# A change to a kernel

A Trainium2 kernel in raw Bass. Each change is traced through the code before it is run; then its result is given, and at the end why.

## The inputs

From the reference program:

~~~python
kernel_name = 'mk_conv_attn_hybrid_d4_conv_nchw256_r2_570b21'
~~~

The reference program's inputs, by name, type and shape:

~~~text
x: float32 [4, 128, 32, 32]
L0_conv_Wq: float32 [128, 128]
L0_conv_Wk: float32 [128, 128]
L0_conv_Wv: float32 [128, 128]
L0_conv_bq: float32 [128]
L0_conv_bk: float32 [128]
L0_conv_bv: float32 [128]
L1_conv_dw_w: float32 [3, 128, 1, 3, 3]
L1_conv_dw_b: float32 [3, 128]
L1_conv_pw_w: float32 [3, 384, 128]
L1_conv_pw_b: float32 [3, 384]
L1_conv_pos_w: float32 [3, 128, 1, 3, 3]
L1_conv_pos_b: float32 [3, 128]
L1_conv_fusion_w: float32 [128, 384]
L1_conv_fusion_b: float32 [128]
L2_attn_WQ: float32 [128, 128]
L2_attn_WK: float32 [128, 128]
L2_attn_WV: float32 [128, 128]
L2_ffn_gate_w: float32 [128, 16]
L2_ffn_gate_b: float32 [16]
L2_ffn_w1: float32 [16, 128, 256]
L2_ffn_w2: float32 [16, 128, 256]
L2_ffn_w3: float32 [16, 256, 128]
L3_attn_edge_index: int32 [2, 32768]
L3_attn_edge_attr: float32 [32768, 3]
L3_attn_Wq: float32 [128, 128]
L3_attn_bq: float32 [128]
L3_attn_Wk: float32 [128, 128]
L3_attn_bk: float32 [128]
L3_attn_Wv: float32 [128, 128]
L3_attn_bv: float32 [128]
L3_attn_Wo: float32 [128, 128]
L3_attn_bo: float32 [128]
L3_attn_We: float32 [3, 8]
L3_attn_be: float32 [8]
L3_ffn_router_w: float32 [8, 128]
L3_ffn_w1: float32 [8, 128, 128]
L3_ffn_b1: float32 [8, 128]
L3_ffn_w2: float32 [8, 128, 128]
L3_ffn_b2: float32 [8, 128]
~~~

## The kernel

This version passes the check below. Parts that the changes do not touch are left out, as marked.

~~~python
import struct
from contextlib import ExitStack
import concourse.bass as bass
from concourse import mybir
F32 = mybir.dt.float32
BF16 = mybir.dt.bfloat16
U16 = mybir.dt.uint16
U32 = mybir.dt.uint32
I32 = mybir.dt.int32
ALU = mybir.AluOpType
ACT = mybir.ActivationFunctionType
AX = mybir.AxisListType
P = 128
B, C, H, W = 4, 128, 32, 32
N = H * W
TILES = B * N // P
HEADS, HD = 8, 16
# ... lines 18 to 31 left out
        for sem in self.sems:
# ... lines 33 to 36 left out
    def __init__(self, eng, sem, base=0):
        self.eng, self.sem, self.base, self.n = eng, sem, base, 0
# ... lines 39 to 42 left out
def hold(eng, sem, value, held):
    eng.wait_ge(sem, value)
    eng.sem_inc(held, 1)
# ... lines 46 to 53 left out
        self.nc, self.ctx, self.ins = nc, ctx, ins
# ... lines 55 to 63 left out
    def sb(self, name, shape, dt, ctx=None):
        return (ctx or self.ctx).enter_context(self.nc.sbuf_tensor(name, shape, dt))
    def psum(self, name, shape, ctx):
        return ctx.enter_context(self.nc.psum_tensor(f"{name}_bank", shape, F32))
    def sem(self, name, ctx):
        return ctx.semaphore(name)
# ... lines 70 to 87 left out
def group_norm(m, name, out_of, eps=1e-5):
    nc = m.nc
    with Stage(nc) as ctx:
        sb = lambda n, s, dt=F32: m.sb(f"{name}_{n}", s, dt, ctx)
# ... lines 92 to 105 left out
        def _(act):
            act.wait_ge(ready, 2)
            act.activation(tmp[:], rstd[:], ACT.Sqrt, bias=epsb[:]).then_inc(rooted, 1)
        @block.vector
        def _(dve):
# ... lines 111 to 119 left out
            step(dve.tensor_tensor(tmp[:], mv[:, :, 0], mv[:, :, 0], ALU.mult))
            step(dve.tensor_copy(moments[:, 0, :], mv[:, :, 0]))
            dve.tensor_tensor(moments[:, 1, :], mv[:, :, 1], tmp[:], ALU.add).then_inc(ready, 1)
            dve.wait_ge(summed, 1)
            step(dve.tensor_copy(flat(gm[:]), ps[:]))
            step(dve.tensor_tensor(tmp[:], gm[:, 0, :], gm[:, 0, :], ALU.mult))
# ... lines 126 to 128 left out
            for b in range(B):
                src, dst = out_of(b)
                last = dve.tensor_scalar(dst, src, gm[:, 0, b:b + 1], rstd[:, b:b + 1], ALU.subtract, ALU.mult)
            step(last)
def token_norm(m, name, keep=None, eps=1e-5):
    nc = m.nc
    G = 4
    with Stage(nc) as ctx:
        sb = lambda n, s, dt=F32: m.sb(f"{name}_{n}", s, dt, ctx)
        xn = keep if keep is not None else sb("xn", [P, TILES, C])
# ... lines 139 to 144 left out
        def _(dve):
# ... lines 146 to 155 left out
            for t in range(TILES):
                dve.tensor_scalar(xn[:, t, :], m.tt[:, t, :], mv[:, t, 0:1], rstd[:, t:t + 1], ALU.subtract, ALU.mult).then_inc(ready, 1)
        @block.scalar
        def _(act):
            act.wait_ge(ready, 1)
            act.activation(root[:], mv[:, :, 1], ACT.Sqrt, bias=epsb[:]).then_inc(rooted, 1)
# ... lines 162 to 174 left out
def one_head_attention(m, name, wq, wk, wv, bq, bk, bv, scale, causal, routed=None):
    nc = m.nc
    T = N // P
    with Stage(nc) as ctx:
        sb = lambda n, s, dt=F32: m.sb(f"{name}_{n}", s, dt, ctx)
# ... lines 180 to 267 left out
        def _(act):
            act.wait_ge(S["loaded"], 16 * (4 if causal else 6))
            def scale_out(b, t):
# ... lines 271 to 274 left out
                act.activation(out[t % 2][:], o_ps[:, 0:C], ACT.Copy, scale=inv[:, t:t + 1]).then_inc(S["scaled"], 1)
            with act.Fori(0, B) as b:
                act.wait_ge(S["qk_made"], b + 1)
                for i, to in enumerate((q, k)):
                    if causal:
                        act.activation(to[:], s_ps[i][:], ACT.Copy).then_inc(S["qk_kept"], 1)
                    else:
                        act.activation(to[:], s_ps[i][:], ACT.Identity, bias=bqk[:, i:i + 1]).then_inc(S["qk_kept"], 1)
                for t in range(T):
# ... lines 284 to 286 left out
                    if causal:
                        act.activation(prob[t % 2][:, 0:width(t)], s_ps[t % 2][:, 0:width(t)], ACT.Exp, bias=neg[:, t:t + 1], scale=scale).then_inc(S["exped"], 1)
                    else:
                        act.activation(prob[t % 2][:], s_ps[t % 2][:], ACT.Exp, bias=neg[:, t:t + 1], accum_out=rows[:, t:t + 1]).then_inc(S["exped"], 1)
# ... lines 291 to 296 left out
        def _(dve):
            dve.wait_ge(S["loaded"], 16 * (4 if causal else 6))
            def add_turned(b, t):
                dve.wait_ge(S["out_turned"], b * T + t + 1)
                tile = at(m.xc, b)[:, t * P:(t + 1) * P]
                dve.tensor_tensor(tile, r_ps[:, 0:P], tile, ALU.add).then_inc(S["added"], 1)
            PER = T * 4 if causal else 0
            with dve.Fori(0, B) as b:
# ... lines 305 to 309 left out
                else:
                    dve.tensor_tensor(v[:], t_ps[:], bvb[:].rearrange("p (o c) -> p o c", o=1).broadcast_to((P, T, C)), ALU.add).then_inc(S["v_kept"], 1)
                def maximum(t):
                    dve.wait_ge(S["scored"], b * T + t + 1)
                    if causal:
                        step(dve.tensor_reduce(neg[:, t:t + 1], s_ps[t % 2][:], AX.X, ALU.max))
                        dve.tensor_scalar(neg[:, t:t + 1], neg[:, t:t + 1], -scale, None, ALU.mult).then_inc(S["maxed"], 1)
                    else:
                        dve.tensor_reduce(neg[:, t:t + 1], s_ps[t % 2][:], AX.X, ALU.max, negate=True).then_inc(S["maxed"], 1)
                def add_output(t):
                    dve.wait_ge(S["mixed"], b * T + t + 1)
                    tile = at(m.xc, b)[:, t * C:(t + 1) * C]
                    dve.scalar_tensor_tensor(out=tile, in0=o_ps[:, 0:C], scalar=inv[:, t:t + 1], in1=tile, op0=ALU.mult,
                                             op1=ALU.add).then_inc(S["added"], 1)
                maximum(0)
                for t in range(T):
                    if causal:
                        dve.wait_ge(S["exped"], b * T + t + 1)
                        pr, n = prob[t % 2], width(t)
                        step(dve.tensor_tensor(pr[:, n - P:n], pr[:, n - P:n], tril[:], ALU.mult))
                        dve.scalar_tensor_tensor(out=pr[:, 0:n], in0=s_ps[t % 2][:, 0:n], scalar=0.0, in1=pr[:, 0:n], op0=ALU.not_equal,
                                                 op1=ALU.mult, accum_out=rows[:, t:t + 1]).then_inc(S["masked"], 1)
# ... lines 332 to 338 left out
                    if causal:
                        dve.wait_ge(S["masked"], b * T + t + 1)
                        step(dve.tensor_scalar(inv[:, t:t + 1], rows[:, t:t + 1], 1e-9, None, ALU.add))
# ... lines 342 to 354 left out
def turn_activations(m, name, out=None):
    nc = m.nc
    G = 4
    with Stage(nc) as ctx:
# ... lines 359 to 376 left out
        if out is not None:
# ... lines 378 to 393 left out
def many_heads_attention(m, name, n, scratch, out, scale, bias_parts=None):
# ... lines 395 to 397 left out
    KB = STACK + (3 if bias_parts is not None else 0)
# ... lines 399 to 410 left out
    with Stage(nc) as ctx:
        sb = lambda nm, s, dt=F32: m.sb(f"{name}_{nm}", s, dt, ctx)
# ... lines 413 to 432 left out
        held, held_pe, held_dve, norm_step = (m.sem(f"{name}_{x}", ctx) for x in ("held", "held_pe", "held_dve", "norm"))
# ... lines 434 to 468 left out
        def _(sp):
            sp.wait_ge(cleared, 2)
            if bias_parts is not None:
                for i in range(NBUF):
                    sp.dma_start(ks[STACK:KB, i, :], bias_parts.rearrange("l h n -> l (h n)")).then_inc(biased, 16)
            def load_qk(b, s, loaded):
                for parts, dram, slots in ((qs, scratch.q, Q_PART), (ks, scratch.k, K_PART)):
                    for slot, level in enumerate(slots):
                        to, src = parts[slot * HD:(slot + 1) * HD, b % NBUF, :], dram[b, level].rearrange("(g r) n -> r g n", r=HD)
                        if s is None:
                            to = to.rearrange("r (g n) -> r g n", g=8)
                        else:
                            to, src = to[:, 4 * s * n:4 * (s + 1) * n], src[:, 4 * s:4 * (s + 1), :]
                            if parts is qs:
# ... lines 483 to 519 left out
        def _(pe):
            if bias_parts is not None:
                pe.wait_ge(biased, 16 * NBUF)
            def wait(sem, value):
                if isinstance(value, int) and value <= 0:
                    return
                if TN < P:
                    hold(pe, sem, value, held_pe)
                else:
                    pe.wait_ge(sem, value)
            def emit(b, slots):
# ... lines 531 to 574 left out
                for k in range(slots):
# ... lines 576 to 579 left out
                    if of is not None:
# ... lines 581 to 584 left out
                    if at_ % T == T - 1 and turned is not None:
                        turn_maxima(turned, at_ // T)
                    if of is not None:
                        second_pass(of, place, (2, 3))
                    of, place = behind(b, k, LAG + 1)
                    if of is not None:
# ... lines 591 to 593 left out
        def _(pool):
            for rows in (qs, ks):
                pool.memset(rows[STACK:KM, :, :].rearrange("p b n -> p (b n)").bitcast(F32), TWO_ONES).then_inc(cleared, 1)
            if not whole:
                with pool.Fori(0, B) as b:
                    for s in range(2):
                        done = 2 * b + s + 1
                        half = out[:, s, bass.ds(b, 1), :].rearrange("p o n -> p (o n)")
                        hold(pool, kept, b * CPB + (s + 1) * NH, held)
                        pool.dma_start(sums_dram, out[HD:P:SLOT, s, bass.ds(b, 1), :].rearrange("p o n -> p (o n)")).then_inc(sums_out, 16)
                        hold(pool, sums_out, (rounds + done) * 16, held)
                        pool.dma_start(spread[:], sums_dram.rearrange("h (c q) -> (h c) q", q=SUMS)).then_inc(sums_in, 16)
                        hold(pool, inverted, done, held)
                        pool.dma_start(inverse_dram.rearrange("h (c q) -> (h c) q", q=SUMS), inverse[:]).then_inc(inverse_out, 16)
                        hold(pool, inverse_out, (rounds + done) * 16, held)
                        pool.dma_start(wide[s][:], inverse_dram.rearrange("h (o n) -> h o n", o=1).broadcast_to((4, SLOT, n))).then_inc(inverse_in, 16)
                        hold(pool, inverse_in, (rounds + done) * 16, held)
                        pool.tensor_tensor(half, half, wide[s][:], ALU.mult).then_inc(divided, 1)
                        hold(pool, divided, done, held)
        @block.scalar
        def _(act):
            def emit(b, slots):
                for k in range(slots):
                    of, place = behind(b, k, LAG)
                    if of is None:
                        continue
                    group = of * SLOTS + place
                    if not isinstance(group, int) or group >= 2:
                        act.wait_ge(mixed, group - 1)
                    for j in range(4):
                        act.wait_ge(scored, 4 * group + j + 1)
                        to = prob[(4 * (group if whole else place) + j) % 8]
                        act.activation(to[:], t_ps[score_bank(of, place, j)[0]][0:TN, 0:CH], ACT.Exp, scale=scale).then_inc(exped, 1)
            over_batches(act, emit)
        @block.vector
        def _(dve):
            def emit(b, slots):
                step = Chain(dve, dve_step, b * CPB * 3)
                done = first_use(b)
                uses = [0]
                def bank():
                    dve.wait_ge(first_made, done[0] + uses[0] + 1)
                    uses[0] += 1
                    return n_ps[(done[1] + uses[0] - 1) % 2]
                def maximum(u):
                    dve.tensor_reduce(mx[:, u % UC:u % UC + 1], bank()[0:TN, 0:n], AX.X, ALU.max, negate=True).then_inc(first_used, 1)
                def rows_of(c):
                    dve.wait_ge(first_used, done[0] + uses[0])
                    split_in_three(dve, step, mparts[:], mx[:], mrest[:]).then_inc(rows_ready, 1)
                    dve.wait_ge(rows_ready, b * CPB + c + 1)
                def keep_rows(of, c):
                    ps = bank()[:].bitcast(BF16)
                    dve.tensor_copy(mrows[(of * CPB + c if whole else c) % NROW][:].rearrange("a b c -> a (b c)"), ps[0:UC, 0:3 * TN]).then_inc(first_used, 1)
                    dve.wait_ge(first_used, done[0] + uses[0])
                    dve.sem_inc(rows_made, 1)
                def keep_output(of, c):
                    s, h = c // NH, c % NH
                    dve.wait_ge(mixed, of * SLOTS + (c + 1) * T)
                    to = out[:, s, bass.ds(of, 1), h * CH:(h + 1) * CH].rearrange("p o n -> p (o n)")
                    dve.tensor_copy(to, o_ps[:, 0:CH]).then_inc(kept, 1)
                def divide(of):
                    hold(dve, kept, (of + 1) * CPB, held_dve)
                    batch = out[:, :, of, :]
                    sums = wide[0][:].rearrange("p (s n) -> p s n", s=2)
                    normed = Chain(dve, norm_step, 4 * of)
                    for s in range(2):
                        last = dve.stream_shuffle(sums[:, s], batch[:, s], [HD + r % HD for r in range(SLOT)])
                        if s == 0:
                            normed(last)
                    hold(dve, norm_step, 4 * of + 1, held_dve)
                    normed(last)
                    normed(dve.reciprocal(wide[0][:], wide[0][:]))
                    normed(dve.tensor_tensor(batch, batch, sums, ALU.mult))
                def invert(of, s):
                    dve.wait_ge(sums_in, (rounds + 2 * of + s + 1) * 16)
                    dve.reciprocal(inverse[:], spread[:]).then_inc(inverted, 1)
                for k in range(slots):
                    if not over(b):
                        for u in range(R * k, R * (k + 1)):
                            maximum(u)
                    turned, place = behind(b, k, 1)
                    if place % T == T - 1 and turned is not None:
                        keep_rows(turned, place // T)
                    if not over(b) and k % T == T - 1:
                        rows_of(k // T)
                    of, place = behind(b, k, LAG + 1)
                    if of is not None and place % T == T - 1:
                        keep_output(of, place // T)
                        if whole and place == SLOTS - 1:
                            divide(of)
                    if not whole:
                        of, place = behind(b, k, LAG + 4)
                        if of is not None and place % (NH * T) == NH * T - 1:
                            invert(of, place // (NH * T))
            over_batches(dve, emit)
def head_inputs(m, name, n, scratch, wq, wk, wv, bq, bk, bv, k_scale=1.0, padded=None, taps=None):
    nc = m.nc
    TN, CH = min(P, n), min(512, n)
    T, NC = n // TN, n // CH
    with Stage(nc) as ctx:
        sb = lambda nm, s, dt=F32: m.sb(f"{name}_{nm}", s, dt, ctx)
        src, wqk, wvp, bqk, bvp = sb("src", [P, n]), sb("wqk", [P, 2, C]), sb("wvp", [P, 8, SLOT]), sb("bqk", [P, 2]), sb("bvp", [P, 8, SLOT])
# ... lines 696 to 702 stand in the diff
        qk_ps = [m.psum(f"{name}_p{i}", [P, 1024], ctx) for i in range(2)]
        v_ps = m.psum(f"{name}_v", [P, 2048], ctx)
        zeroed, loaded, staged, qk_made, v_made, qk_kept, taken, cast, left, split, stored = (
            m.sem(f"{name}_{z}", ctx) for z in ("zeroed", "loaded", "staged", "qk_made", "v_made", "qk_kept", "taken", "cast", "left", "split", "stored"))
        held = m.sem(f"{name}_held", ctx)
        block = ctx.enter_context(nc.Block())
        column = lambda a: a.rearrange("(c o) -> c o", o=1)
        @block.sync
        def _(sp):
            sp.dma_start(wqk[:, 0, :], wq).then_inc(loaded, 16)
            sp.dma_start(wqk[:, 1, :], wk).then_inc(loaded, 16)
            sp.dma_start(bqk[:, 0:1], column(bq)).then_inc(loaded, 16)
            sp.dma_start(bqk[:, 1:2], column(bk)).then_inc(loaded, 16)
            sp.wait_ge(zeroed, 2)
            sp.dma_start(wvp[:, :, 0:HD], wv.rearrange("c (h d) -> c h d", d=HD)).then_inc(loaded, 16)
            sp.dma_start(bvp[:, :, 0:HD], bv.rearrange("(o h d) -> o h d", o=1, d=HD).broadcast_to((P, HEADS, HD))).then_inc(loaded, 16)
            for b in range(B):
                sp.wait_ge(stored, b * 48 + 96)
                for i, dram in enumerate((scratch.q, scratch.k)):
                    sp.wait_ge(split, 2 * b + i + 1)
                    sp.dma_start(dram[b].rearrange("l p n -> p l n"), parts[i][:, b % 2, :].rearrange("p (l n) -> p l n", l=3)).then_inc(stored, 16)
                sp.wait_ge(taken, b + 2)
                sp.dma_start(scratch.v[b], v[:, b % 2, :].rearrange("p (t c) -> p t c", t=T)).then_inc(stored, 16)
            sp.wait_ge(stored, (B + 2) * 48)
        def part(b, i, level):
            return parts[i][:, bass.ds(b % 2, 1), level * n:(level + 1) * n].rearrange("p o n -> p (o n)")
        def window(b, i):
            batch = padded[:, bass.ds(b, 1), :, :].rearrange("p o y x -> p (o y) x")
            return batch[:, i // 3:i // 3 + size, i % 3:i % 3 + size]
        image = lambda t: t[:].rearrange("p (y x) -> p y x", x=size)
        @block.gpsimd
        def _(pool):
            pool.memset(wvp[:], 0.0).then_inc(zeroed, 1)
            pool.memset(bvp[:], 1.0).then_inc(zeroed, 1)
            if taps is not None:
                with pool.Fori(0, B) as b:
                    for i in range(1, SHARED):
# ... lines 740 to 757 stand in the diff
                    act.activation(part(b, i, 0), x[i][:], ACT.Copy).then_inc(cast, 1)
# ... lines 759 to 774 stand in the diff
                cast_batch(b, True)
            cast_batch(B - 1, False)
        @block.tensor
        def _(pe):
            pe.wait_ge(loaded, 96)
            with pe.Fori(0, B) as b:
                pe.wait_ge(staged, b + 1)
                pe.wait_ge(qk_kept, 2 * b + 2)
                for i in range(2):
                    for c in range(NC):
                        pe.matmul(qk_ps[i][:, c * CH:(c + 1) * CH], wqk[:, i, :], src[:, c * CH:(c + 1) * CH], start=True, stop=True).then_inc(qk_made, 1)
                pe.wait_ge(taken, b + 1)
                for t in range(T):
                    last = pe.matmul(v_ps[0:TN, t * 256:(t + 1) * 256], src[:, t * TN:(t + 1) * TN], wvp[:].rearrange("p h d -> p (h d)"), start=True, stop=True)
                last.then_inc(v_made, 1)
        @block.vector
        def _(dve):
            dve.wait_ge(loaded, 96)
            dve.sem_inc(taken, 1)
            dve.sem_inc(stored, 96)
            def convolve(b, i):
                weight = taps[:, 0, i:i + 1]
                if i == 0:
                    dve.tensor_scalar(image(sums), window(b, 0), weight, taps[:, 0, 9:10], ALU.mult, ALU.add).then_inc(tapped, 1)
                else:
                    dve.wait_ge(tapped, b * 8 + i)
                    dve.scalar_tensor_tensor(out=image(sums if i < 8 else src), in0=window(b, i), scalar=weight, in1=image(sums), op0=ALU.mult, op1=ALU.add).then_inc(tapped if i < 8 else staged, 1)
            def split_batch(b, further):
                def taps_of_next(*which):
                    if taps is not None and further:
                        for i in which:
                            if i == 8:
                                dve.wait_ge(v_made, b + 1)
                            convolve(b + 1, i)
                if taps is not None and further:
                    dve.wait_ge(staged, b + 1)
                if taps is not None:
# ... lines 812 to 818 stand in the diff
                    dve.wait_ge(qk_made, 2 * NC * b + NC * (i + 1))
                    if taps is not None:
                        dve.scalar_tensor_tensor(out=x[i][:], in0=qk_ps[i][:, 0:n], scalar=bqk[:, i:i + 1], in1=pos[:], op0=ALU.add, op1=ALU.add).then_inc(qk_kept, 1)
                    else:
                        dve.tensor_scalar(x[i][:], qk_ps[i][:, 0:n], bqk[:, i:i + 1], (1.0, k_scale)[i], ALU.add, ALU.mult).then_inc(qk_kept, 1)
                    taps_of_next(5 + i)
                dve.wait_ge(stored, b * 48 + 48)
                dve.wait_ge(v_made, b + 1)
                flat_bias = bvp[0:TN].rearrange("p h d -> p (h d)").rearrange("p (o c) -> p o c", o=1).broadcast_to((TN, T, 8 * SLOT))
                to = v[:, bass.ds(b % 2, 1), :].rearrange("p o (t c) -> p (o t) c", t=T)
                dve.tensor_tensor(to, v_ps[0:TN, 0:T * 256].rearrange("p (t c) -> p t c", c=256), flat_bias, ALU.add).then_inc(taken, 1)
                for i in range(2):
                    dve.wait_ge(cast, 4 * b + 1 + i)
                    dve.tensor_tensor(rest[i][:], x[i][:], part(b, i, 0), ALU.subtract).then_inc(left, 1)
                    taps_of_next(7 + i)
                for i in range(2):
                    dve.wait_ge(cast, 4 * b + 3 + i)
                    dve.tensor_tensor(part(b, i, 2), rest[i][:], part(b, i, 1), ALU.subtract).then_inc(split, 1)
            if taps is not None:
                for i in range(9):
                    convolve(0, i)
            with dve.Fori(0, B - 1) as b:
                split_batch(b, True)
            split_batch(B - 1, False)
class Picks:
    def __init__(self, m, ctx, name, n_experts):
        self.one_hot = [m.sb(f"{name}_pick{i}", [P, TILES, n_experts], F32, ctx) for i in range(2)]
        self.weight = m.sb(f"{name}_weight", [P, TILES, 2], F32, ctx)
        self.slots = [m.sb(f"{name}_slots{i}", [P, TILES], U32, ctx) for i in range(2)]
def route(m, name, n_experts, gate, gate_bias, picks, combine=None, combineT=None):
    nc = m.nc
    E = n_experts
    with Stage(nc) as ctx:
        sb = lambda nm, s, dt=F32: m.sb(f"{name}_{nm}", s, dt, ctx)
        gw, gb, logits, iota = sb("gw", [P, E]), sb("gb", [P, E]), sb("logits", [P, TILES, E]), sb("iota", [P, E])
        top, index, indexf = sb("top", [P, TILES, 8]), sb("index", [P, TILES, 8], U32), sb("indexf", [P, TILES, 2])
        gap, odds, weight = sb("gap", [P, TILES]), sb("odds", [P, TILES]), picks.weight
        ps = m.psum(f"{name}_ps", [P, TILES, E], ctx)
        dT_ps = [m.psum(f"{name}_d{i}", [P, 512], ctx) for i in range(2)] if combineT is not None else None
        loaded, made, counted, compared, exped, combined, turned, taken, dve_step = (
            m.sem(f"{name}_{x}", ctx) for x in ("loaded", "made", "counted", "compared", "exped", "combined", "turned", "taken", "dve"))
        block = ctx.enter_context(nc.Block())
        n_loads = 2 if gate_bias is not None else 1
        @block.sync
        def _(sp):
            sp.dma_start(gw[:], gate).then_inc(loaded, 16)
            if gate_bias is not None:
                sp.dma_start(gb[:], gate_bias.rearrange("(o e) -> o e", o=1).broadcast_to((P, E))).then_inc(loaded, 16)
        @block.gpsimd
        def _(pool):
            pool.iota(iota[:], pattern=[[1, E]], base=0, channel_multiplier=0, allow_small_or_imprecise_dtypes=True).then_inc(counted, 1)
        @block.tensor
        def _(pe):
            pe.wait_ge(loaded, 16 * n_loads)
            for t in range(TILES):
                last = pe.matmul(ps[:, t, :], m.xnT[:].rearrange("p b n -> p (b n)")[:, t * P:(t + 1) * P], gw[:], start=True, stop=True)
            last.then_inc(made, 1)
            if combineT is not None:
                pe.wait_ge(combined, 1)
                for g in range(TILES // 4):
                    if g >= 2:
                        pe.wait_ge(taken, g - 1)
                    for t in range(4):
                        last = pe.transpose(dT_ps[g % 2][0:E, t * P:(t + 1) * P], combine[:, 4 * g + t, :], m.ident[:])
                    last.then_inc(turned, 1)
        @block.scalar
        def _(act):
            act.wait_ge(compared, 1)
            act.activation(odds[:], gap[:], ACT.Exp).then_inc(exped, 1)
        @block.vector
        def _(dve):
            step = Chain(dve, dve_step)
            dve.wait_ge(made, 1)
            if gate_bias is not None:
                step(dve.tensor_tensor(logits[:], ps[:], gb[:].rearrange("p (o e) -> p o e", o=1).broadcast_to((P, TILES, E)), ALU.add))
            else:
                step(dve.tensor_copy(logits[:], ps[:]))
            for t in range(TILES):
                last = dve.max(top[:, t, :], logits[:, t, :])
            step(last)
            for t in range(TILES):
                last = dve.max_index(index[:, t, :], top[:, t, :], logits[:, t, :])
# ... lines 901 to 904 left out
            step(dve.tensor_scalar(weight[:, :, 1], odds[:], 1.0, None, ALU.add))
            step(dve.reciprocal(weight[:, :, 0], weight[:, :, 1]))
            step(dve.tensor_tensor(weight[:, :, 1], weight[:, :, 0], odds[:], ALU.mult))
# ... lines 908 to 911 left out
            if combine is not None:
                for i, to in enumerate(picks.one_hot):
                    step(dve.tensor_tensor(to[:], to[:], weight[:, :, i:i + 1].broadcast_to((P, TILES, E)), ALU.mult))
                dve.tensor_tensor(combine[:], picks.one_hot[0][:], picks.one_hot[1][:], ALU.add).then_inc(combined, 1)
            if combineT is not None:
# ... lines 917 to 928 left out
def clear_routed(sp, pool, routed, zeros, zeroed, cleared):
    if pool is not None:
        pool.memset(zeros[:], 0.0).then_inc(zeroed, 1)
    if sp is not None:
# ... lines 933 to 937 left out
def edge_bias(m, name, ctx, targets, attributes, we, be, bias_parts):
# ... lines 939 to 942 left out
    sb = lambda nm, s, dt=F32: m.sb(f"{name}_{nm}", s, dt, ctx)
# ... lines 944 to 946 left out
    place, miss, best, found, index = sb("place", [P, CHUNKS, KEYS]), sb("miss", [P, CHUNKS, KEYS]), sb("best", [P, KEYS]), sb("found", [P, KEYS]), sb("index", [P, KEYS], U32)
    rows, rowsT, wb = sb("rows", [P, KEYS, 4]), sb("rowsT", [4, N]), sb("wb", [4, HEADS])
    bias, rest, parts = sb("bias", [HEADS, N]), sb("rest", [HEADS, N]), sb("parts", [HEADS, 3, N], BF16)
# ... lines 950 to 978 left out
    def vector(dve):
# ... lines 980 to 982 left out
        step(dve.tensor_scalar(c_[:], a[:], 0.0, float(N), ALU.is_lt, ALU.mult))
        step(dve.tensor_tensor(a[:], a[:], c_[:], ALU.add))
        step(dve.tensor_scalar(c_[:], a[:], 0.0, float(2 * N), ALU.is_lt, ALU.mult))
# ... lines 986 to 997 left out
        step(dve.tensor_scalar(miss[:], place[:], float(CHUNK), float(2 * EDGES), ALU.is_ge, ALU.mult))
        for i in range(CHUNKS):
            last = dve.scalar_tensor_tensor(out=place[:, i, :], in0=place[:, i, :], scalar=float(i * CHUNK), in1=miss[:, i, :], op0=ALU.add, op1=ALU.add)
# ... lines 1001 to 1007 left out
        dve.tensor_tensor(rows[:], rows[:], found[:].rearrange("p (k o) -> p k o", o=1).broadcast_to((P, KEYS, 4)), ALU.mult).then_inc(masked, 1)
# ... lines 1009 to 1011 left out
        step(dve.tensor_copy(bias[:], b_ps[0:HEADS, :]))
        split_in_three(dve, step, parts[:], bias[:], rest[:]).then_inc(split, 1)
# ... lines 1014 to 1033 left out
def dispatch_tokens(m, name, picks, routed, xn, weights, beside):
    nc = m.nc
    E = picks.one_hot[0].shape[2]
    with Stage(nc) as ctx:
        beside_sync, beside_prepare, beside_gpsimd, beside_vector, beside_tensor = beside(ctx)
        weights_loaded = m.sem(f"{name}_weights_loaded", ctx)
        sb = lambda nm, s, dt=F32: m.sb(f"{name}_{nm}", s, dt, ctx)
        before, ones = sb("before", [P, P]), sb("ones", [P, P])
# ... lines 1042 to 1075 left out
        def _(dve):
            step = Chain(dve, dve_step)
            dve.tensor_tensor(both[:], picks.one_hot[0][:], picks.one_hot[1][:], ALU.add).then_inc(ready, 1)
# ... lines 1079 to 1084 left out
            while d < TILES:
                a, b = scan[now], scan[1 - now]
                dve.tensor_copy(b[:, 0:d, :], a[:, 0:d, :])
                step(dve.tensor_tensor(b[:, d:TILES, :], a[:, d:TILES, :], a[:, 0:TILES - d, :], ALU.add))
                now, d = 1 - now, 2 * d
            base, slot = scan[now], scan[1 - now]
            step(dve.tensor_tensor(count[:], base[:, TILES - 1, :], total[:, TILES - 1, :], ALU.add))
            step(dve.tensor_scalar(tiles_i[:], count[:], float(P - 1), None, ALU.add))
# ... lines 1093 to 1096 left out
            while d < E:
                a, b = ends[now], ends[1 - now]
                dve.tensor_copy(b[:, 0:d], a[:, 0:d])
                step(dve.tensor_tensor(b[:, d:E], a[:, d:E], a[:, 0:E - d], ALU.add))
# ... lines 1101 to 1103 left out
            step(dve.tensor_scalar(start[:], start[:], float(P), None, ALU.mult))
            step(dve.tensor_tensor(slot[:], base[:], within_ps[:], ALU.add))
            step(dve.tensor_tensor(slot[:], slot[:], start[:].rearrange("p (o e) -> p o e", o=1).broadcast_to((P, TILES, E)), ALU.add))
            for i in range(2):
                step(dve.tensor_tensor(both[:], slot[:], picks.one_hot[i][:], ALU.mult))
                step(dve.tensor_reduce(slotf[:, i, :], both[:], AX.X, ALU.add))
# ... lines 1110 to 1113 left out
            step(dve.tensor_reduce(expert[:], past[:], AX.X, ALU.add))
# ... lines 1115 to 1117 left out
def routed_experts(m, name, n_experts, weights, routed):
# ... lines 1119 to 1122 left out
    with Stage(nc) as ctx:
        sb = lambda nm, s, dt=F32: m.sb(f"{name}_{nm}", s, dt, ctx)
# ... lines 1125 to 1204 left out
        def _(dve):
# ... lines 1206 to 1210 left out
            with dve.Fori(0, STEPS) as i:
                def make(j):
                    dve.wait_ge(gated, i * ST + j + 1)
                    dve.wait_ge(turned, i * ST + j + 1)
                    dve.tensor_tensor(hid[j % 2][:], gate[j % 2][:], h_ps[j % 2][:, hidden:2 * hidden], ALU.mult).then_inc(made, 1)
# ... lines 1216 to 1231 left out
def collect_tokens(m, name, picks, routed):
    nc = m.nc
    GROUP = TILES // len(m.fetched)
    with Stage(nc) as ctx:
# ... lines 1236 to 1245 left out
        def _(dve):
            for g, fetched in enumerate(m.fetched):
                dve.wait_ge(fetched, 2 * GROUP * 16)
                for i in range(2):
                    if i == 1:
                        dve.wait_ge(added, (2 * g + 1) * GROUP)
                    for t in range(g * GROUP, (g + 1) * GROUP):
                        dve.scalar_tensor_tensor(out=m.tt[:, t, :], in0=got[:, t, i, :], scalar=picks.weight[:, t, i:i + 1], in1=m.tt[:, t, :],
                                                 op0=ALU.mult, op1=ALU.add).then_inc(added, 1)
def gelu_experts(m, name, n_experts, w1, b1, w2, b2, combine, combineT, xn):
# ... lines 1256 to 1258 left out
    with Stage(nc) as ctx:
        sb = lambda nm, s, dt=F32: m.sb(f"{name}_{nm}", s, dt, ctx)
# ... lines 1261 to 1297 left out
        def _(act):
            act.wait_ge(loaded, 64)
            with act.Fori(0, GROUPS) as g:
                for e in range(E):
# ... lines 1302 to 1304 left out
                    act.activation(hid[e % 2][:], h_ps[e % 2][:], ACT.Gelu, bias=b1s[:, e:e + 1]).then_inc(made, 1)
        @block.vector
        def _(dve):
            dve.sem_inc(added, 2)
            with dve.Fori(0, GROUPS) as g:
# ... lines 1310 to 1312 left out
                dve.tensor_tensor(group, group, b_ps[:].rearrange("p (t c) -> p t c", c=C), ALU.add).then_inc(bias_added, 1)
                dve.wait_ge(bias_added, 2 * g + 1)
                dve.tensor_tensor(group, group, xn[:, bass.ds(g * TG, TG), :], ALU.add).then_inc(bias_added, 1)
                dve.wait_ge(bias_added, 2 * g + 2)
                for e in range(E):
                    dve.wait_ge(mixed, g * E + e + 1)
                    dve.wait_ge(added, 2 + g * E + e)
                    for t in range(TG):
                        tile = m.tt[:, bass.ds(g * TG + t, 1), :].rearrange("p o c -> p (o c)")
                        weight = combine[:, bass.ds(g * TG + t, 1), e:e + 1].rearrange("p o e -> p (o e)")
                        last = dve.scalar_tensor_tensor(out=tile, in0=o_ps[e % 2][:, t * P:(t + 1) * P], scalar=weight, in1=tile, op0=ALU.mult, op1=ALU.add)
# ... lines 1324 to 1330 left out
def output_projection(m, name, heads_out, wo, bo):
    nc = m.nc
    T = N // P
    with Stage(nc) as ctx:
        sb = lambda nm, s, dt=F32: m.sb(f"{name}_{nm}", s, dt, ctx)
# ... lines 1336 to 1358 left out
        def _(dve):
            dve.wait_ge(loaded, 9 * 16)
            dve.sem_inc(taken, 1)
            with dve.Fori(0, B) as b:
                dve.tensor_copy(src[:], heads_out[:, :, bass.ds(b, 1), :].rearrange("p h o n -> p (h o) n")).then_inc(staged, 1)
                dve.wait_ge(made, b + 1)
                dve.tensor_tensor(total[:], ps[:], bob[:].rearrange("p (o c) -> p o c", o=1).broadcast_to((P, T, C)), ALU.add).then_inc(taken, 1)
                dve.wait_ge(taken, b + 2)
                tokens = at(m.xc, b)
                dve.tensor_tensor(tokens, tokens, total[:].rearrange("p t c -> p (t c)"), ALU.add).then_inc(added, 1)
def pool_by_two(m, name, src, size, dst):
    nc = m.nc
    half = size // 2
    with Stage(nc) as ctx:
# ... lines 1373 to 1377 left out
        def _(dve):
            step = Chain(dve, step_sem)
            step(dve.memset(dst[:], 0.0))
            for b in range(B):
                last = dve.tensor_tensor(pair[:, b], src[:, b, 1:size + 1, 1:size + 1:2], src[:, b, 1:size + 1, 2:size + 2:2], ALU.add)
            step(last)
            for b in range(B):
                last = dve.tensor_tensor(four[:, b], pair[:, b, 0:size:2, :], pair[:, b, 1:size:2, :], ALU.add)
            step(last)
            for b in range(B):
                last = dve.tensor_scalar(dst[:, b, 1:half + 1, 1:half + 1], four[:, b], 0.25, None, ALU.mult)
            step(last)
def fuse_scales(m, name, outs, fusion_w, fusion_b):
    nc = m.nc
    with Stage(nc) as ctx:
        sb = lambda nm, s, dt=F32: m.sb(f"{name}_{nm}", s, dt, ctx)
# ... lines 1394 to 1436 left out
        def _(dve):
            dve.wait_ge(loaded, LOADED)
            dve.sem_inc(added, 1)
            def fuse_batch(b, further):
# ... lines 1441 to 1443 left out
                if further:
# ... lines 1445 to 1447 left out
                dve.scalar_tensor_tensor(out=batch, in0=ps[:], scalar=fb[:, 0:1], in1=batch, op0=ALU.add, op1=ALU.add).then_inc(added, 1)
# ... lines 1449 to 1455 left out
def scaled_attention_block(m, ins):
    nc = m.nc
    sizes = (H, H // 2, H // 4)
    with ExitStack() as outer:
        outs = [m.sb(f"scale{i}_out", [P, 2, B, s * s], F32, outer) for i, s in enumerate(sizes)]
        scratch = [HeadScratch(nc, f"scale{i}", s * s) for i, s in enumerate(sizes)]
        with Stage(nc) as ctx:
            padded = [m.sb(f"padded{i}", [P, B, s + 2, s + 2], F32, ctx) for i, s in enumerate(sizes)]
            taps = [m.sb(f"taps{i}", [P, 2, 10], F32, ctx) for i in range(3)]
            tap_loaded = m.sem("tap_loaded", ctx)
            bordered = m.sem("bordered", ctx)
            with nc.Block() as block:
                @block.sync
                def _(sp):
                    for i in range(3):
                        for j, kind in enumerate(("dw", "pos")):
                            sp.dma_start(taps[i][:, j, 0:9], ins[f"L1_conv_{kind}_w"][i].rearrange("c o y x -> c (o y x)")).then_inc(tap_loaded, 16)
                            sp.dma_start(taps[i][:, j, 9:10], ins[f"L1_conv_{kind}_b"][i].rearrange("(c o) -> c o", o=1)).then_inc(tap_loaded, 16)
# ... lines 1474 to 1482 left out
            for i, s in enumerate(sizes):
                pw, pb = ins["L1_conv_pw_w"], ins["L1_conv_pw_b"]
                head_inputs(m, f"in{i}", s * s, scratch[i], *(pw[i, :, j * C:(j + 1) * C] for j in range(3)),
                            *(pb[i, j * C:(j + 1) * C] for j in range(3)), padded=padded[i], taps=taps[i])
# ... lines 1487 to 1555 left out
~~~

## The check

Each version is built for the chip and then run in the instruction-level simulator with its race detector on. The run must end, and the outputs must be finite and agree with the reference within bounds. A version can fail by a data race, a semaphore race, a deadlock, NaN or inf, wrong values, a read of memory that it has not written, or a refusal by the build. The simulator fills memory that was never written with NaN and refuses most reads of bytes that still belong to an earlier tile.

## Change 1, to the kernel above

~~~diff
--- before.py
+++ after.py
@@ -696,7 +696,7 @@
         v = sb("values", [TN, 2, T * HEADS * SLOT])
         size = int(n ** 0.5)
         SHARED = 5
-        pos, sums = (sb(x, [P, n]) if taps is not None else None for x in ("pos", "tap_sums"))
+        pos, shared, sums = (sb(x, [P, n]) if taps is not None else None for x in ("pos", "shared", "tap_sums"))
         product = [sb(f"product{i}", [P, n]) if taps is not None else None for i in range(2)]
         tapped, pos_made, pos_added = (m.sem(f"{name}_{z}", ctx) for z in ("tapped", "pos_made", "pos_added"))
         x, rest, parts = [sb(f"x{i}", [P, n]) for i in range(2)], [sb(f"rest{i}", [P, n]) for i in range(2)], [sb(f"parts{i}", [P, 2, 3 * n], BF16) for i in range(2)]
@@ -740,18 +740,21 @@
                         hold(pool, pos_made, SHARED * b + i + 1, held)
                         if i >= 2:
                             hold(pool, pos_added, 8 * b + i - 1, held)
-                        pool.tensor_tensor(pos[:], pos[:], product[i % 2][:], ALU.add).then_inc(pos_added, 1)
+                        pool.tensor_tensor(shared[:], shared[:], product[i % 2][:], ALU.add).then_inc(pos_added, 1)
         @block.scalar
         def _(act):
-            def place(b, which):
-                for i in which:
+            def place(b):
+                for i in range(SHARED):
                     if i == 0:
-                        act.activation(image(pos), window(b, 0), ACT.Identity, bias=taps[:, 1, 9:10], scale=taps[:, 1, 0:1]).then_inc(pos_made, 1)
+                        act.activation(image(shared), window(b, 0), ACT.Identity, bias=taps[:, 1, 9:10], scale=taps[:, 1, 0:1]).then_inc(pos_made, 1)
                     else:
                         if i >= 3:
                             act.wait_ge(pos_added, 8 * b + i - 2)
                         act.activation(image(product[i % 2]), window(b, i), ACT.Copy, scale=taps[:, 1, i:i + 1]).then_inc(pos_made, 1)
             def cast_batch(b, further):
+                if taps is not None and further:
+                    act.wait_ge(pos_added, 8 * b + SHARED)
+                    place(b + 1)
                 act.wait_ge(stored, b * 48 + 48)
                 for i in range(2):
                     act.wait_ge(qk_kept, 2 * b + 3 + i)
@@ -759,16 +762,12 @@
                 if taps is None and further:
                     act.wait_ge(v_made, b + 1)
                     act.activation(src[:], at(m.xnT, b + 1), ACT.Copy).then_inc(staged, 1)
-                if taps is not None and further:
-                    place(b + 1, range(2))
                 for i in range(2):
                     act.wait_ge(left, 2 * b + i + 1)
                     act.activation(part(b, i, 1), rest[i][:], ACT.Copy).then_inc(cast, 1)
-                if taps is not None and further:
-                    place(b + 1, range(2, SHARED))
             act.sem_inc(qk_kept, 2)
             if taps is not None:
-                place(0, range(SHARED))
+                place(0)
             else:
                 act.activation(src[:], m.xnT[:, 0, :], ACT.Copy).then_inc(staged, 1)
             with act.Fori(0, B - 1) as b:
@@ -812,7 +811,7 @@
                     for j, i in enumerate(range(SHARED, 9)):
                         taps_of_next(j)
                         dve.wait_ge(pos_added, 8 * b + i - 1)
-                        dve.scalar_tensor_tensor(out=image(pos), in0=window(b, i), scalar=taps[:, 1, i:i + 1], in1=image(pos), op0=ALU.mult, op1=ALU.add).then_inc(pos_added, 1)
+                        dve.scalar_tensor_tensor(out=image(pos), in0=window(b, i), scalar=taps[:, 1, i:i + 1], in1=image(shared if i == SHARED else pos), op0=ALU.mult, op1=ALU.add).then_inc(pos_added, 1)
                     taps_of_next(9 - SHARED)
                     dve.wait_ge(pos_added, 8 * b + 8)
                 for i in range(2):
~~~

### Trace

1. Hunks in order.
 - Hunk 1 adds an SBUF tensor `shared` of `[P, n]` F32, unpacked beside `pos` and `sums`.
 - Hunk 2, gpsimd: the add of `product[i % 2]` now accumulates into `shared` instead of `pos`. Its waits and its `pos_added` increment stay.
 - Hunk 2, scalar: `place(b)` does all of `range(SHARED)` at once, tap 0 writes `shared`, and `cast_batch` calls `place(b + 1)` at its start after `act.wait_ge(pos_added, 8 * b + SHARED)`.
 - Hunk 3 removes the two later `place` calls and makes the first one `place(0)`.
 - Hunk 4, vector: tap `SHARED` reads `shared` as `in1`; all taps 5 to 8 write `pos`.

2. Names and space. The generator yields one value per string, so three targets take three strings. The `taps is None` case gives None three times, and `shared` is used only where `taps` exists. The growth is n * 4 bytes, 4096 per partition at n = 1024. The other allocations are partly unseen, so no total can be formed. Each `sb` call carries its own name.

3. Who writes `shared` before it is read? ACT tap 0 writes the whole image from `window(b, 0)`, then increments `pos_made`. Pool tap 1 holds on `pos_made >= 5b + 2`, which needs the increments of taps 0 and 1. Vector tap 5 waits `pos_added >= 8b + 4`, the four pool adds. It writes all of `pos` before tap 6 reads it. No NaN path here. All operands are SBUF F32, legal for ACT, Pool and DVE.

4. Is `shared` overwritten too early? For batch 0, pool adds bring `pos_added` to 4, vector tap 5 reads `shared` and brings it to 5, and ACT waits for 8 * 0 + 5 = 5 before tap 0 of batch 1. No other increment can supply that fifth count in batch 0, since pool's batch 1 tap 1 depends on ACT passing this wait. The write after read on `shared` is closed by `act.wait_ge(pos_added, 8 * b + SHARED)`.

5. Are the product buffers free? Batch b + 1 tap 1 writes `product[1]`, last read by pool tap 3 of batch b (count 8b + 3). Tap 2 writes `product[0]`, last read by pool tap 4 (count 8b + 4). The wait at 8b + 5 covers both. Taps 3 and 4 wait for 8(b + 1) + 1 and 8(b + 1) + 2, after pool taps 1 and 2 of the new batch. These close.

6. What did the removed placement supply? The old `place(b + 1, range(2))` came after `act.wait_ge(qk_kept, 2 * b + 3 + i)`. The vector increments `qk_kept` only after `dve.wait_ge(pos_added, 8 * b + 8)`. So in the old text pool could not touch `pos_added` for batch b + 1 before the vector had finished all eight counts of batch b. The new text passes at 8b + 5, three counts earlier.

7. Which increments of `pos_added` can now coexist? Take b = 0.
 - Vector tap 5 completes: 5. ACT wakes and issues batch 1 tap 0 (`pos_made` 6) and tap 1 (`pos_made` 7).
 - Pool, in its loop trip b = 1, i = 1, holds on `pos_made >= 5 * 1 + 1 + 1 = 7`. The `if i >= 2` hold does not apply to i = 1. It adds and increments `pos_added`.
 - Meanwhile the vector runs `taps_of_next(1)`, waits `pos_added >= 5`, issues tap 6 (its increment), runs `taps_of_next(2)`, waits 6, issues tap 7, waits 7, issues tap 8, and waits 8.
 So from value 5 onward two engines increment the same semaphore: vector taps 6, 7, 8, and one from pool.

8. Can a wait be met by the wrong one? The vector's wait for 6 before tap 7 is meant to see tap 6 done. If pool's increment lands first, 5 + 1 = 6 passes with tap 6 possibly still in flight, and tap 7 reads `pos` that tap 6 writes. The same holds for 7 before tap 8 and for 8 before the `qk_kept` instruction that reads `pos`. Does anything else order pool's add after vector taps 6 to 8? ACT has no further wait before its taps 0 and 1, and pool's only printed hold is on `pos_made`. The removed block left nothing in its place.

9. Does a wait between the vector's taps close it from the other side? `taps_of_next(2)` calls `convolve(1, 2)`, which waits `tapped` for `convolve(1, 1)`, issued before tap 6. So it says nothing about tap 6. The Vector page of the Trainium skill says that the DRAIN does not make a same-engine read after write safe, so queue order alone does not cover it.

10. How close are the timings? On ACT two activations of 1024 elements cost roughly a microsecond each, and a pool two-input add is about twice the vector's cost at the same size. The vector's five instructions from `taps_of_next(1)` to tap 7 cost about a microsecond or a little more each. Pool's increment therefore falls near taps 7 and 8. A wait that either increment can satisfy exists whatever the exact times are.

11. Can pool run further ahead, or can anything hang? Pool tap 2 of batch 1 holds on `pos_added >= 8 * 1 + 1 = 9`, which needs all 8 counts of batch 0 plus pool's own one. So only one increment runs ahead. ACT sits in `place(b + 1)` at tap 3 waiting for 8b + 9, which arrives without ACT's casts: the vector's taps 6 to 8 and `convolve(b + 1, 0..4)` need only earlier vector work and `staged`. The tap 8 convolution that waits for `v_made` comes later. Then ACT goes on to the casts. No cycle appears.

12. The last trip. `cast_batch(B - 1, False)` and `split_batch(B - 1, False)` place nothing, so batch 3 has no overlap. The loop trips b = 0, 1, 2 each repeat step 7. Values end balanced: 5 ACT and 8 `pos_added` counts per batch.

13. Weighing. The `shared` and product reuse is ordered, and no hang or missing write was found. The fault is that pool's first `pos_added` increment of batch b + 1 is unordered with the vector's taps 6 to 8 of batch b, so the vector's waits at 8b + 6 to 8b + 8 can be met by different increments. Possible stale reads of `pos` follow from that and come after it. The forecast is a semaphore race in the first head-input stage, trip b = 0.

Verdict before the run: it fails with a semaphore race (chance of passing: 4 in 100).

### Result

The version failed with a semaphore race.

~~~text
SemaphoreRace: Pool (I-906) increments semaphore 154:in0_pos_added from 7 to 8 and is not ordered after DVE (I-16715)'s wait for it >= 6, which can be met by DVE (I-1152) (incremented it to 6) and also by this update: on hardware the wait may pass after either.
~~~

## Trying a fix

Steps 7 and 8 found it: DVE I-1152 is tap 6 of batch 0, whose count 6 the DVE wait before tap 7 expects; the Pool update from 7 to 8 is tap 1 of batch 1. That add lacks a hold for the eight counts of batch 0.

~~~diff
--- before.py
+++ after.py
@@ -739,6 +739,5 @@
                     for i in range(1, SHARED):
                         hold(pool, pos_made, SHARED * b + i + 1, held)
-                        if i >= 2:
-                            hold(pool, pos_added, 8 * b + i - 1, held)
+                        hold(pool, pos_added, 8 * b + i - 1, held)
                         pool.tensor_tensor(shared[:], shared[:], product[i % 2][:], ALU.add).then_inc(pos_added, 1)
         @block.scalar
~~~

At i = 1 the hold is for 8 * b, so the first Pool increment of a batch follows all eight counts of the last one, and ACT keeps its early wait at 8 * b + SHARED. Vector taps 6 to 8 need nothing from the new Pool add, so no cycle forms. The next tap 5 follows the reads of pos through qk_kept and cast. A small risk is the wait for 0 at b = 0. Chance of passing: 91 in 100.

The patched version passed the check.

The run confirms that the hold for `8 * b` ends the reported race and that the wait for 0 at b = 0 is accepted; the patched version was not run on a chip. The patch cures the fault. It gives up the overlap of Pool's tap 1 add with vector taps 6 to 8. The count in `pos_added` needs that order; the data in `shared` does not. ACT's early placement stays.

## Why change 1 failed

The deciding rule is that an increment which a wait did not count, but by which it can also be met, must be ordered after that wait, or after the increments that it counted. The message states the first half; the second is how the race detector judges, and the new hold for `8 * b` satisfies it.

Before the change, `place(b + 1, range(2))` followed the `qk_kept` waits, themselves behind `dve.wait_ge(pos_added, 8 * b + 8)`.

Chip harm is unclear. The Vector page measured one intervening DVE op removing staleness, and `taps_of_next` puts one between taps.

The trace in hindsight. Steps 7 and 8 decided it, and the message confirms the semaphore, the wait and the two engines. Step 10 is false in "The vector's five instructions from `taps_of_next(1)` to tap 7": they are four, namely `convolve(1, 1)`, tap 6, `convolve(1, 2)` and tap 7. Only that step's timing estimate rested on the count; the forecast did not. Step 9 cites the DRAIN rule but leaves out the page's measurement that one intervening DVE op removes the stale read, so stale `pos` on a chip stays unproven. The failing run settles the unordered count, not wrong data. The absence of a second fault in steps 2 to 5 and 11 fits the patched version passing.

To carry over. When a change starts the next batch earlier and two engines increment one counting semaphore, check that the first increment of the new batch is still ordered after every wait on the old batch's counts, or after the increments that those waits count. If it is not, hold that increment for the old batch's full count, or, to keep the overlap, give each incrementing engine its own semaphore.
